# A change to a kernel

A Trainium2 kernel in raw Bass for eight cores. Each change is traced through the code before it is run; then its result is given, and at the end why.

## The inputs

From the reference program:

~~~python
kernel_name = 'mk_macaron_d1_jaxref_1024_57edb3'
def setup_inputs(seed: int = 0):
    np.random.seed(seed)
    _w = jnp.asarray
    def _L0_attn_setup():
        import jax, jax.numpy as jnp
        import numpy as np
        MAX_DIST = 8
        GUIDANCE_WEIGHT = 0.4
        EPS_MAG = 1e-06
        EPS_COS = 1e-08
        EPS_WSUM = 1e-08
        key = jax.random.key(seed)
        k1, k2 = jax.random.split(key)
        embeddings = jax.random.normal(k1, (4, 2048, 1024), dtype=jnp.float32)
        guidance_trajectories = jax.random.normal(k2, (512, 1024), dtype=jnp.float32)
        return {'embeddings': embeddings, 'guidance_trajectories': guidance_trajectories}
    _L0_attn_in = _L0_attn_setup()
    def _L0_ffn_setup():
        import jax, jax.numpy as jnp
        import numpy as np
        EPS = 1e-08
        def _ternary_linear(x, w):
            alpha = jnp.mean(jnp.abs(w))
            w_t = jnp.sign(w) * (jnp.abs(w) > 0.5 * alpha).astype(w.dtype)
            w_q = w + jax.lax.stop_gradient(w_t - w)
            d = x.shape[-1]
            rms = jnp.sqrt(jnp.sum(x * x, axis=-1, keepdims=True)) / jnp.sqrt(jnp.asarray(d, x.dtype))
            x_norm = x / (rms + EPS)
            return jnp.einsum('bsd,fd->bsf', x_norm, w_q)
        key = jax.random.key(seed)
        k1, k2, k3 = jax.random.split(key, 3)
        d_model, d_ff = (1024, 4096)
        B, S = (4, 4096)
        x = jax.random.normal(k1, (B, S, d_model), dtype=jnp.float32)
        w_up = jax.random.normal(k2, (d_ff, d_model), dtype=jnp.float32) * 0.02
        w_down = jax.random.normal(k3, (d_model, d_ff), dtype=jnp.float32) * 0.02
        return {'x': x, 'w_up': w_up, 'w_down': w_down}
    _L0_ffn_in = _L0_ffn_setup()
    _d = {
        "L0_attn_embeddings": _L0_attn_in["embeddings"],
        "L0_attn_guidance_trajectories": _L0_attn_in["guidance_trajectories"],
        "L0_ffn_w_up": _L0_ffn_in["w_up"],
        "L0_ffn_w_down": _L0_ffn_in["w_down"],
    }
    _x0 = _d["L0_attn_embeddings"]
    _d["L0_attn_embeddings"] = jax.random.normal(jax.random.fold_in(jax.random.key(seed), 1), (8, 4096, 1024), dtype=_x0.dtype)
    del _x0
    return _d
~~~

## The kernel

This version passes the check below.

~~~python
import numpy as np
import concourse.bass as bass
import concourse.mybir as mybir
from concourse.bass_utils import run_bass_kernel_spmd
F32 = mybir.dt.float32
BF16 = mybir.dt.bfloat16
FP8 = mybir.dt.float8e4
AF = mybir.ActivationFunctionType
ALU = mybir.AluOpType
AX = mybir.AxisListType
S, D, G, F = 4096, 1024, 512, 4096
NCORE = 8
B = 256
DT, FT, GT = D // 128, F // 128, G // 128
NP = FT // 2
NQ = DT // 2
def wait(e, sem, value):
    if value > 0:
        e.wait_ge(sem, value)
def build(T=S):
    NB = T // B
    nc = bass.Bass("TRN2", target_bir_lowering=False)
    x_hbm = nc.dram_tensor("xT", [D, T], F32, kind="ExternalInput").ap()
    out_hbm = nc.dram_tensor("out", [D, T], F32, kind="ExternalOutput").ap()
    guid_hbm = nc.dram_tensor("guid", [G, D], F32, kind="ExternalInput").ap()
    guidT_hbm = nc.dram_tensor("guidT", [D, G], F32, kind="ExternalInput").ap()
    wup_hbm = nc.dram_tensor("wupT", [D, F], F32, kind="ExternalInput").ap()
    wdn_hbm = nc.dram_tensor("wdnT", [F, D], F32, kind="ExternalInput").ap()
    x_blk = x_hbm.rearrange("(t p) n -> p t n", p=128)
    out_blk = out_hbm.rearrange("(t p) n -> p t n", p=128)
    wup_v = wup_hbm.rearrange("(t p) f -> p t f", p=128)
    wdn_v = wdn_hbm.rearrange("(t p) d -> p t d", p=128)
    ARENA = 212544
    base, _ = nc.bump_sbuf(ARENA)
    off = [0]
    offs = {}
    def sb(name, cols, dtype, at=None):
        nbytes = cols * mybir.dt.size(dtype)
        if at is None:
            off[0] = (off[0] + 31) // 32 * 32
            at = off[0]
            off[0] += nbytes
        offs[name] = at
        return nc.alloc_sbuf_tensor_at(name, [128, cols], dtype, offset=base + at).ap()
    def tiles(ap, n):
        return ap.rearrange("p (t n) -> p t n", t=n)
    w8u = tiles(sb("w8u", DT * F, FP8), DT)
    w8d = tiles(sb("w8d", FT * D, FP8), FT)
    gsTf = sb("gsT", DT * G, F32)
    gsT = tiles(gsTf, DT)
    gd = tiles(sb("gd", GT * D, F32), GT)
    xn_h = sb("xn_h", DT * B, BF16)
    xn_l = sb("xn_l", DT * B, BF16)
    g_h = tiles(sb("g_h", FT * B, BF16), FT)
    g_l = tiles(sb("g_l", FT * B, BF16), FT)
    X = [sb(f"X{i}", DT * B, F32) for i in range(2)]
    cb = sb("cb", DT * B, F32)
    sq = sb("sq", DT * B, F32)
    dl = sb("dl", DT * B, F32)
    QTf = sb("QT", GT * B, F32, at=offs["dl"])
    QT = tiles(QTf, GT)
    YW = B + 8
    lnf = sb("ln", DT * YW, F32)
    ln = tiles(lnf, DT)
    P = [sb(f"P{i}", G, F32) for i in range(2)]
    gsq = sb("gsq", DT * G, F32, at=offs["g_h"])
    acc = sb("acc", 2 * B, F32)
    sA = sb("sA", B, F32)
    sB = sb("sB", B, F32)
    g32 = [sb(f"g32_{i}", 2 * B, F32) for i in range(2)]
    tern = sb("tern", 4096, FP8, at=offs["g32_0"])
    fA = sb("fA", B, F32)
    fB = sb("fB", B, F32)
    sS = sb("sS", B, F32)
    mg = sb("mg", B, F32)
    t2w = sb("t2w", YW, F32)
    t2k = sb("t2k", 7, F32)
    al = sb("al", B, F32)
    iw = sb("iw", B, F32)
    ones = sb("ones", 128, F32)
    bandC = sb("bandC", 128, F32)
    bandC0 = sb("bandC0", 128, F32)
    bandP = sb("bandP", 8, F32)
    bcs = [sb(f"bcs{i}", 128, F32) for i in range(2)]
    bps = [sb(f"bps{i}", 8, F32) for i in range(2)]
    qc = sb("qc", GT * 7, F32)
    lnc = sb("lnc", DT, F32)
    yc = sb("yc", DT * 7, F32)
    j8 = sb("j8", 8, F32)
    s8 = sb("s8", 8, F32)
    eps5 = sb("eps5", 1, F32)
    tiny = sb("tiny", 1, F32)
    wsum = sb("wsum", 128, F32)
    thr = sb("thr", 4, F32)
    cols = {n: sb(n, 2, F32) for n in ("mgc", "t2c", "imc", "anc", "rc", "mx", "nb", "sm", "be")}
    assert off[0] <= ARENA, f"SBUF over budget: {off[0]}"
    STG = offs["gsT"]
    stage = [sb(f"stage{i}", 4096, F32, at=STG + 16384 * i) for i in range(8)]
    assert STG + 8 * 16384 <= offs["g32_0"]
    junk = sb("junk", 4096, BF16, at=offs["w8d"])
    bank = [nc.alloc_psum_tensor(f"bank{i}", [128, 512], F32).ap() for i in range(8)]
    M, O, ST, SIM, IB = bank[0:2], bank[2:4], bank[4], bank[5:7], bank[7]
    INF = [IB, SIM[0], SIM[1], IB]
    FIRST = 29
    def sem(name):
        return nc.alloc_semaphore(name)
    s_const, s_band = sem("constants_made"), sem("bands_masked")
    s_wu = [sem(f"wup_piece_{i}") for i in range(8)]
    s_wd = [sem(f"wdn_piece_{i}") for i in range(8)]
    s_guid, s_guidT = sem("guid_loaded"), sem("guidT_loaded")
    s_cb, s_res = sem("x_loaded_for_norm"), [sem(f"x_loaded_residual_{i}") for i in range(2)]
    s_out = [sem(f"out_stored_{i}") for i in range(2)]
    s_ramp, s_abs, s_absd = sem("ramps_scaled"), sem("wup_abs_sums"), sem("wdn_abs_sums")
    s_th, s_thp, s_tu, s_td = sem("threshold_steps"), sem("threshold_spread"), sem("wup_ternary"), sem("wdn_ternary")
    s_gsq, s_gt, s_gn, s_grt, s_gi, s_gs = (sem("guid_squares"), sem("guid_square_tree"), sem("guid_norms_pe"),
                                           sem("guid_norm_root"), sem("guid_inverse"), sem("guid_scaled"))
    s_mm1, s_mm2, s_ssq = sem("first_matmul_pair"), sem("second_matmul_pair"), sem("gelu_square_sums")
    s_gelu, s_gsqr, s_rt = sem("gelu_pair"), sem("gelu_squared_pair"), sem("gelu_rms_root")
    s_hi, s_lo, s_acc = sem("gelu_high_pair"), sem("gelu_low_pair"), sem("gelu_square_added")
    s_sc, s_evm, s_x = sem("out_scale_steps"), sem("out_scaled_pair"), sem("residual_added_pair")
    s_xn, s_xh, s_xl = sem("rows_normalised"), sem("rows_high"), sem("rows_low")
    s_t1, s_m1, s_c1, s_q1, s_u1, s_v1, s_r1, s_a1 = (
        sem("n1_row_tree"), sem("n1_mean_pe"), sem("n1_centred"), sem("n1_squared"), sem("n1_square_tree"),
        sem("n1_var_pe"), sem("n1_roots"), sem("n1_scale_steps"))
    s_t2, s_m2, s_c2, s_q2, s_u2, s_v2, s_r2, s_a2 = (
        sem("n2_row_tree"), sem("n2_mean_pe"), sem("n2_centred"), sem("n2_squared"), sem("n2_square_tree"),
        sem("n2_var_pe"), sem("n2_roots"), sem("n2_scale_steps"))
    s_ta, s_ma, s_ca, s_qa, s_ua, s_va, s_ra, s_aa = (
        sem("na_row_tree"), sem("na_mean_pe"), sem("na_centred"), sem("na_squared"), sem("na_square_tree"),
        sem("na_var_pe"), sem("na_root"), sem("na_scale"))
    s_ln, s_lnc, s_dl, s_dq, s_ud, s_mag = (sem("ln_rows"), sem("ln_carried"), sem("steps_taken"),
                                           sem("steps_squared"), sem("step_square_tree"), sem("magnitudes_pe"))
    s_mr, s_th2 = sem("magnitude_roots"), sem("magnitude_tanh")
    s_tk = sem("tanh_carried")
    s_al, s_cc, s_y, s_yc, s_u, s_iw = (sem("alpha_steps"), sem("column_steps"), sem("weighted_steps"),
                                        sem("weighted_carried"), sem("window_sums"), sem("weight_sums"))
    s_sim, s_mx, s_nb, s_exp, s_rs, s_be, s_bd = (sem("sims_tile"), sem("sims_max"), sem("sims_bias"), sem("exp_tile"),
                                                  sem("exp_inverse"), sem("beta"), sem("band_scaled"))
    s_qt, s_qe, s_qf, s_inf, s_ie, s_iv = (sem("q_tile"), sem("q_evacuated"), sem("q_carried"), sem("influence_pair"),
                                          sem("influence_steps"), sem("attention_added"))
    def f1(b):
        return 0 if b == 0 else 2 * b - 1
    def f2(b):
        return 2 * b + 2 if b < NB - 1 else 2 * NB - 1
    def pairs(x):
        return x.rearrange("p (t n) -> p t n", t=2)
    def wide(x, n):
        return x.unsqueeze(1).to_broadcast([128, n, B])
    def sync_prog(e):
        for g in range(8):
            e.dma_start(out=tiles(stage[g], DT), in_=wup_v[:, :, g * 512:(g + 1) * 512]).then_inc(s_wu[g], 16)
        for g in range(8):
            e.wait_ge(s_tu, 2 * g + 2)
            e.dma_start(out=tiles(stage[g], 4), in_=wdn_v[:, 4 * g:4 * g + 4, :]).then_inc(s_wd[g], 16)
        e.wait_ge(s_td, 16)
        e.dma_start(out=tiles(cb, DT), in_=x_blk[:, :, 0:B]).then_inc(s_cb, 16)
        e.dma_start(out=gsT, in_=guidT_hbm.rearrange("(t p) g -> p t g", p=128)).then_inc(s_guidT, 16)
        e.dma_start(out=gd, in_=guid_hbm.rearrange("(t p) d -> p t d", p=128)).then_inc(s_guid, 16)
        for i in range(-1, NB):
            if i + 1 < NB:
                b = i + 1
                if b >= 2:
                    e.wait_ge(s_out[b % 2], 16 * (b // 2))
                e.dma_start(out=tiles(X[b % 2], DT),
                            in_=x_blk[:, :, b * B:(b + 1) * B]).then_inc(s_res[b % 2], 16)
            if i + 2 < NB:
                b = i + 2
                e.wait_ge(s_xl, f1(b - 1) + 1)
                e.dma_start(out=tiles(cb, DT), in_=x_blk[:, :, b * B:(b + 1) * B]).then_inc(s_cb, 16)
            if i >= 0:
                e.wait_ge(s_x, 4 * f2(i) + 4)
                e.dma_start(out=out_blk[:, :, i * B:(i + 1) * B], in_=tiles(X[i % 2], DT)).then_inc(s_out[i % 2], 16)
        for k in range(2):
            e.wait_ge(s_out[k], 16 * ((NB + 1 - k) // 2))
    def gpsimd_prog(e):
        e.memset(ones, 1.0 / D).then_inc(s_const, 1)
        e.memset(eps5, 1e-5).then_inc(s_const, 1)
        e.memset(tiny, 1e-30).then_inc(s_const, 1)
        e.iota(bandC, pattern=[[-1, 128]], base=7, channel_multiplier=1,
               allow_small_or_imprecise_dtypes=True).then_inc(s_const, 1)
        e.iota(bandP, pattern=[[-1, 8]], base=-121, channel_multiplier=1,
               allow_small_or_imprecise_dtypes=True).then_inc(s_const, 1)
        e.iota(j8, pattern=[[0, 8]], base=-1, channel_multiplier=1,
               allow_small_or_imprecise_dtypes=True).then_inc(s_const, 1)
        e.iota(s8, pattern=[[1, 8]], base=-1, channel_multiplier=0,
               allow_small_or_imprecise_dtypes=True).then_inc(s_const, 1)
        e.wait_ge(s_ramp, 3)
        e.affine_select(out=bandC, in_=bandC, pattern=[[-1, 128]], compare_op=ALU.is_ge, fill=0.0,
                        base=7, channel_multiplier=1).then_inc(s_band, 1)
        e.wait_ge(s_band, 1)
        e.affine_select(out=bandC, in_=bandC, pattern=[[1, 128]], compare_op=ALU.is_ge, fill=0.0,
                        base=0, channel_multiplier=-1).then_inc(s_band, 1)
        e.wait_ge(s_ramp, 6)
        e.affine_select(out=bandP, in_=bandP, pattern=[[-1, 8]], compare_op=ALU.is_ge, fill=0.0,
                        base=-121, channel_multiplier=1).then_inc(s_band, 1)
        e.wait_ge(s_ramp, 11)
        e.affine_select(out=j8, in_=j8, pattern=[[0, 8]], compare_op=ALU.is_ge, fill=0.0,
                        base=-1, channel_multiplier=1).then_inc(s_band, 1)
        e.wait_ge(s_band, 4)
        e.affine_select(out=j8, in_=j8, pattern=[[1, 8]], compare_op=ALU.is_ge, fill=0.0,
                        base=0, channel_multiplier=-1).then_inc(s_band, 1)
        e.wait_ge(s_ramp, 12)
        e.affine_select(out=bandC0, in_=bandC0, pattern=[[0, 128]], compare_op=ALU.is_ge, fill=0.0,
                        base=-1, channel_multiplier=1).then_inc(s_band, 1)
    def vector_prog(e):
        n = 0
        for t, made in ((bandC, 4), (bandP, 5)):
            e.wait_ge(s_const, made)
            e.tensor_scalar_mul(t, t, 0.9).then_inc(s_ramp, 1)
            e.wait_ge(s_ramp, n + 1)
            e.tensor_scalar_mul(t, t, 1.0 / 7.0).then_inc(s_ramp, 1)
            e.wait_ge(s_ramp, n + 2)
            e.tensor_scalar_add(t, t, 0.1).then_inc(s_ramp, 1)
            n += 3
        e.wait_ge(s_const, 7)
        e.tensor_scalar_max(s8, s8, 1.0).then_inc(s_ramp, 1)
        e.wait_ge(s_ramp, 7)
        e.reciprocal(s8, s8).then_inc(s_ramp, 1)
        e.tensor_scalar_mul(j8, j8, 0.9).then_inc(s_ramp, 1)
        e.wait_ge(s_ramp, 9)
        e.tensor_mul(j8, j8, s8).then_inc(s_ramp, 1)
        e.wait_ge(s_ramp, 10)
        e.tensor_scalar_add(j8, j8, 0.1).then_inc(s_ramp, 1)
        e.wait_ge(s_band, 2)
        e.tensor_copy(bandC0, bandC).then_inc(s_ramp, 1)
        e.wait_ge(s_band, 6)
        e.tensor_copy(bandC0[:, 0:8], j8).then_inc(s_ramp, 1)
        def threshold(k, n):
            e.tensor_reduce(thr[:, 0:1], wsum[:, 64 * k:64 * k + 64], AX.X, ALU.add).then_inc(s_th, 1)
            e.wait_ge(s_thp, k + 1)
            e.tensor_scalar_mul(thr[:, 1:2], ST[:, 0:1], 0.5 * D / float(F * D)).then_inc(s_th, 1)
            e.wait_ge(s_th, n + 2)
            e.tensor_scalar_mul(thr[:, 2:3], thr[:, 1:2], -1.0).then_inc(s_th, 1)
            e.wait_ge(s_th, n + 3)
        def ternary(g, src, dst, done):
            wait(e, done, 2 * g)
            e.tensor_scalar(tern, src, thr[:, 2:3], None, ALU.is_lt, saturate=False).then_inc(done, 1)
            e.wait_ge(done, 2 * g + 1)
            n_t = dst.shape[1]
            e.scalar_tensor_tensor(dst, tiles(src, n_t), thr[:, 1:2], tiles(tern, n_t),
                                   ALU.is_gt, ALU.subtract, saturate=False).then_inc(done, 1)
        for g in range(8):
            e.wait_ge(s_wu[g], 16)
            e.tensor_reduce(wsum[:, 8 * g:8 * g + 8], tiles(stage[g], 8), AX.X, ALU.add,
                            apply_absolute_value=True).then_inc(s_abs, 1)
        e.wait_ge(s_abs, 8)
        threshold(0, 0)
        for g in range(8):
            ternary(g, stage[g], w8u[:, :, g * 512:(g + 1) * 512], s_tu)
        e.wait_ge(s_absd, 64)
        threshold(1, 3)
        for g in range(8):
            ternary(g, stage[g], w8d[:, 4 * g:4 * g + 4, :], s_td)
        def tree(dst, src, done, n):
            e.tensor_add(dst[:, 0:4 * B], src[:, 0:4 * B], src[:, 4 * B:8 * B]).then_inc(done, 1)
            e.wait_ge(done, n + 1)
            e.tensor_add(dst[:, 0:2 * B], dst[:, 0:2 * B], dst[:, 2 * B:4 * B]).then_inc(done, 1)
            e.wait_ge(done, n + 2)
            e.tensor_add(dst[:, 0:B], dst[:, 0:B], dst[:, B:2 * B]).then_inc(done, 1)
        def to_rows(f, c, scale, s_scale, v):
            e.wait_ge(s_scale, v)
            e.tensor_mul(tiles(c, DT), tiles(c, DT), wide(scale, DT)).then_inc(s_xn, 1)
            e.wait_ge(s_xn, f + 1)
            wait(e, s_mm1, 16 * f)
            e.tensor_copy(xn_h, c).then_inc(s_xh, 1)
            e.wait_ge(s_xh, f + 1)
            e.tensor_sub(xn_l, c, xn_h).then_inc(s_xl, 1)
        def rms_scale(a, b, s_root, s_a, n):
            e.wait_ge(s_root, n + 2)
            e.scalar_tensor_tensor(a, b, 1e-8, a, ALU.mult, ALU.add).then_inc(s_a, 1)
            e.wait_ge(s_a, n + 1)
            e.reciprocal(a, a).then_inc(s_a, 1)
        def ffn_pair(f, p):
            k = 16 * f + p
            g = g32[p % 2]
            e.wait_ge(s_gelu, k + 1)
            wait(e, s_mm2, 4 * f)
            gh = g_h[:, 2 * p:2 * p + 2, :]
            gl = g_l[:, 2 * p:2 * p + 2, :]
            e.tensor_copy(gh, pairs(g)).then_inc(s_hi, 1)
            e.wait_ge(s_hi, k + 1)
            e.tensor_sub(gl, pairs(g), gh).then_inc(s_lo, 1)
            e.wait_ge(s_gsqr, k + 1)
            if p == 0:
                wait(e, s_ssq, f)
                e.tensor_copy(acc, g).then_inc(s_acc, 1)
            else:
                e.wait_ge(s_acc, k)
                e.tensor_add(acc, acc, g).then_inc(s_acc, 1)
        def ffn_scale(f):
            e.wait_ge(s_rt, f + 1)
            wait(e, s_x, 4 * f)
            e.tensor_scalar_add(sS, sS, 2e-8).then_inc(s_sc, 1)
            e.wait_ge(s_sc, 2 * f + 1)
            e.reciprocal(sS, sS).then_inc(s_sc, 1)
        def ffn_out(f, q, x, res):
            e.wait_ge(s_mm2, 4 * f + q + 1)
            if q == 0:
                e.wait_ge(s_sc, 2 * f + 2)
                if res is not None:
                    e.wait_ge(*res)
            o = O[q % 2]
            e.tensor_mul(pairs(o), pairs(o), wide(sS, 2)).then_inc(s_evm, 1)
            e.wait_ge(s_evm, 4 * f + q + 1)
            xs = x[:, 2 * q * B:(2 * q + 2) * B]
            e.tensor_add(xs, o, xs).then_inc(s_x, 1)
        def n1_mean(b):
            e.wait_ge(s_cb, 16 * (b + 1))
            if b >= 2:
                e.wait_ge(s_u, 8 * (b - 1))
            if b == 2:
                e.wait_ge(s_ie, FIRST)
            wait(e, s_v1, b)
            tree(lnf, cb, s_t1, 3 * b)
        def n1_centre(b):
            e.wait_ge(s_m1, b + 1)
            m = (SIM[0] if b >= 2 else ST)[:, 0:B]
            e.tensor_sub(tiles(cb, DT), tiles(cb, DT), wide(m, DT)).then_inc(s_c1, 1)
        def n1_var(b):
            e.wait_ge(s_q1, b + 1)
            tree(lnf, lnf, s_u1, 3 * b)
        def n1_rows(b):
            rms_scale(fA, fB, s_r1, s_a1, 2 * b)
            to_rows(f1(b), cb, fA, s_a1, 2 * b + 2)
        def n2_mean(b):
            e.wait_ge(s_iv, 4 * b + 4)
            tree(sq, X[b % 2], s_t2, 3 * b)
        def n2_centre(b):
            e.wait_ge(s_m2, b + 1)
            e.wait_ge(s_inf, 4 * b + 4)
            e.tensor_sub(tiles(dl, DT), tiles(X[b % 2], DT), wide(ST[:, 0:B], DT)).then_inc(s_c2, 1)
        def n2_var(b):
            e.wait_ge(s_q2, b + 1)
            tree(sq, sq, s_u2, 3 * b)
        def n2_rows(b):
            rms_scale(sA, sB, s_r2, s_a2, 2 * b)
            to_rows(f2(b), dl, sA, s_a2, 2 * b + 2)
        def na_mean(b):
            e.wait_ge(s_x, 4 * f1(b) + 4)
            wait(e, s_v2, b)
            tree(sq, X[b % 2], s_ta, 3 * b)
        def na_centre(b):
            e.wait_ge(s_ma, b + 1)
            e.wait_ge(s_v1, min(b + 2, NB))
            e.tensor_sub(ln[:, :, 1:B + 1], tiles(X[b % 2], DT), wide(ST[:, 0:B], DT)).then_inc(s_ca, 1)
        def na_var(b):
            e.wait_ge(s_qa, b + 1)
            tree(sq, sq, s_ua, 3 * b)
        def na_rows(b):
            e.wait_ge(s_ra, b + 1)
            e.reciprocal(sB, sB).then_inc(s_aa, 1)
            e.wait_ge(s_aa, b + 1)
            e.tensor_mul(ln[:, :, 1:B + 1], ln[:, :, 1:B + 1], wide(sB, DT)).then_inc(s_ln, 1)
        def na_steps(b):
            e.wait_ge(s_ln, b + 1)
            before = lnc.unsqueeze(2) if b else ln[:, :, 1:2]
            e.tensor_copy(ln[:, :, 0:1], before).then_inc(s_lnc, 1)
            e.wait_ge(s_lnc, 2 * b + 1)
            e.tensor_copy(lnc.unsqueeze(2), ln[:, :, B:B + 1]).then_inc(s_lnc, 1)
            e.tensor_sub(tiles(dl, DT), ln[:, :, 1:B + 1], ln[:, :, 0:B]).then_inc(s_dl, 1)
        def na_mag(b):
            e.wait_ge(s_dq, b + 1)
            tree(sq, sq, s_ud, 3 * b)
        def at_alpha(b):
            e.wait_ge(s_mr, 2 * b + 1)
            e.reciprocal(al, mg).then_inc(s_al, 1)
            e.wait_ge(s_th2, 2 * b + 1)
            e.wait_ge(s_al, 3 * b + 1)
            e.tensor_mul(al, al, t2w[:, 7:B + 7]).then_inc(s_al, 1)
            e.wait_ge(s_al, 3 * b + 2)
            e.scalar_tensor_tensor(al, mg, 1e-6, al, ALU.is_gt, ALU.mult).then_inc(s_al, 1)
        def at_columns(b):
            c, n = cols, 6 * b
            e.wait_ge(s_mr, 2 * b + 2)
            e.reciprocal(c["imc"], c["mgc"]).then_inc(s_cc, 1)
            e.wait_ge(s_cc, n + 1)
            e.tensor_mul(c["anc"], c["mgc"], c["imc"]).then_inc(s_cc, 1)
            e.wait_ge(s_cc, n + 2)
            e.tensor_scalar(c["anc"], c["anc"], 1e-8, 0.5, ALU.max, ALU.mult).then_inc(s_cc, 1)
            e.wait_ge(s_cc, n + 3)
            e.reciprocal(c["anc"], c["anc"]).then_inc(s_cc, 1)
            e.wait_ge(s_cc, n + 4)
            e.tensor_mul(c["rc"], c["imc"], c["anc"]).then_inc(s_cc, 1)
            e.wait_ge(s_cc, n + 5)
            e.scalar_tensor_tensor(c["rc"], c["mgc"], 1e-6, c["rc"], ALU.is_gt, ALU.mult).then_inc(s_cc, 1)
        def at_max(b, k):
            t = 2 * b + k
            e.wait_ge(s_sim, t + 1)
            e.reduce_max(cols["mx"][:, k:k + 1], SIM[k], AX.X).then_inc(s_mx, 1)
            e.wait_ge(s_mx, t + 1)
            e.wait_ge(s_cc, 6 * b + 6)
            e.scalar_tensor_tensor(cols["nb"][:, k:k + 1], cols["rc"][:, k:k + 1], -1.0, cols["mx"][:, k:k + 1],
                                   ALU.mult, ALU.mult).then_inc(s_nb, 1)
        def at_beta(b, k):
            t = 2 * b + k
            sl = slice(k, k + 1)
            e.wait_ge(s_exp, t + 1)
            e.reciprocal(cols["sm"][:, sl], cols["sm"][:, sl]).then_inc(s_rs, 1)
            e.wait_ge(s_rs, t + 1)
            e.scalar_tensor_tensor(cols["be"][:, sl], cols["t2c"][:, sl], 0.4, cols["sm"][:, sl],
                                   ALU.mult, ALU.mult).then_inc(s_be, 1)
            e.wait_ge(s_be, t + 1)
            if t >= 2:
                e.wait_ge(s_qt, t - 1)
            e.tensor_scalar(bcs[k], bandC0 if t == 0 else bandC, cols["be"][:, sl], None, ALU.mult)
            e.tensor_scalar(bps[k], bandP, cols["be"][:, sl], None, ALU.mult).then_inc(s_bd, 1)
        def at_weighted(b):
            y = ln
            e.wait_ge(s_al, 3 * b + 3)
            e.tensor_mul(y[:, :, 7:B + 7], tiles(dl, DT), wide(al, DT)).then_inc(s_y, 1)
            if b:
                e.wait_ge(s_yc, 2 * b)
                e.tensor_copy(y[:, :, 0:7], tiles(yc, DT)).then_inc(s_yc, 1)
                e.wait_ge(s_tk, 2 * b)
                e.tensor_copy(t2w[:, 0:7], t2k).then_inc(s_tk, 1)
            else:
                e.memset(y[:, :, 0:7], 0.0).then_inc(s_yc, 1)
                e.memset(t2w[:, 0:7], 0.0).then_inc(s_tk, 1)
            e.wait_ge(s_y, b + 1)
            e.wait_ge(s_yc, 2 * b + 1)
            e.tensor_copy(tiles(yc, DT), y[:, :, B:B + 7]).then_inc(s_yc, 1)
        W = [0.1 + 0.9 * k / 7.0 for k in range(8)]
        def at_window(b, ks):
            y, u = ln, tiles(sq, DT)
            for k in ks:
                src = y[:, :, k:k + B]
                if k == 0:
                    e.wait_ge(s_yc, 2 * b + 2)
                    e.wait_ge(s_mag, b + 1)
                    e.tensor_scalar(u, src, 0.6 * W[0], None, ALU.mult).then_inc(s_u, 1)
                else:
                    e.wait_ge(s_u, 8 * b + k)
                    e.scalar_tensor_tensor(u, src, 0.6 * W[k], u, ALU.mult, ALU.add).then_inc(s_u, 1)
        def at_first_window():
            y, u = ln, tiles(sq, DT)
            e.wait_ge(s_u, 8)
            e.memset(u[:, :, 0:8], 0.0).then_inc(s_ie, 1)
            n = 1
            for p in range(1, 8):
                for j in range(1, p + 1):
                    c = 0.1 + 0.9 * (j - 1) / max(p - 1, 1)
                    e.wait_ge(s_ie, n)
                    e.scalar_tensor_tensor(u[:, :, p:p + 1], y[:, :, 7 + j:8 + j], 0.6 * c, u[:, :, p:p + 1],
                                           ALU.mult, ALU.add).then_inc(s_ie, 1)
                    n += 1
            return n
        NW = 10
        def at_weights(b):
            n = b * NW + (29 if b else 0)
            e.wait_ge(s_th2, 2 * b + 1)
            e.wait_ge(s_tk, 2 * b + 1)
            e.tensor_copy(t2k, t2w[:, B:B + 7]).then_inc(s_tk, 1)
            for k in range(8):
                src = t2w[:, k:k + B]
                if k == 0:
                    e.wait_ge(s_yc, 2 * b + 2)
                    wait(e, s_iv, 4 * b)
                    e.tensor_scalar(iw, src, W[0], None, ALU.mult).then_inc(s_iw, 1)
                else:
                    e.wait_ge(s_iw, n)
                    e.scalar_tensor_tensor(iw, src, W[k], iw, ALU.mult, ALU.add).then_inc(s_iw, 1)
                n += 1
            if b == 0:
                e.wait_ge(s_iw, n)
                e.memset(iw[:, 0:8], 0.0).then_inc(s_iw, 1)
                n += 1
                for p in range(1, 8):
                    for j in range(1, p + 1):
                        c = 0.1 + 0.9 * (j - 1) / max(p - 1, 1)
                        e.wait_ge(s_iw, n)
                        e.scalar_tensor_tensor(iw[:, p:p + 1], t2w[:, 7 + j:8 + j], c, iw[:, p:p + 1],
                                               ALU.mult, ALU.add).then_inc(s_iw, 1)
                        n += 1
            e.wait_ge(s_iw, n)
            e.tensor_scalar_max(iw, iw, 1e-8).then_inc(s_iw, 1)
            e.wait_ge(s_iw, n + 1)
            e.reciprocal(iw, iw).then_inc(s_iw, 1)
        def iw_done(b):
            return (b + 1) * NW + 29
        def q_carry(b):
            e.wait_ge(s_qe, 2 * b + 2)
            k = tiles(ST[:, 0:56], 2)
            if b:
                e.wait_ge(s_qf, 3 * b)
                e.tensor_add(QT[:, :, 0:7], QT[:, :, 0:7], tiles(qc, GT)).then_inc(s_qf, 1)
            else:
                e.tensor_copy(QT[:, :, 0:7], QT[:, :, 0:7]).then_inc(s_qf, 1)
            e.tensor_add(QT[:, :, 128:135], QT[:, :, 128:135], tiles(k[:, 0, :], GT)).then_inc(s_qf, 1)
            e.wait_ge(s_qf, 3 * b + 1)
            e.tensor_copy(qc, k[:, 1, :]).then_inc(s_qf, 1)
        def at_out(b, q):
            n = FIRST + 8 * b + 2 * q
            sl = slice(2 * q * B, (2 * q + 2) * B)
            e.wait_ge(s_inf, 4 * b + q + 1)
            if q == 0:
                e.wait_ge(s_u, 8 * b + 8)
                e.wait_ge(s_iw, iw_done(b))
                e.wait_ge(s_ie, FIRST)
            e.tensor_add(sq[:, sl], INF[q], sq[:, sl]).then_inc(s_ie, 1)
            e.wait_ge(s_ie, n + 1)
            e.tensor_mul(tiles(sq[:, sl], 2), tiles(sq[:, sl], 2), wide(iw, 2)).then_inc(s_ie, 1)
            e.wait_ge(s_ie, n + 2)
            e.tensor_add(X[b % 2][:, sl], X[b % 2][:, sl], sq[:, sl]).then_inc(s_iv, 1)
        e.wait_ge(s_td, 16)
        n1_mean(0)
        n1_centre(0)
        n1_var(0)
        n1_rows(0)
        e.wait_ge(s_gsq, 1)
        e.tensor_add(gsq[:, 0:2048], gsq[:, 0:2048], gsq[:, 2048:4096]).then_inc(s_gt, 1)
        e.wait_ge(s_gt, 1)
        e.tensor_add(gsq[:, 0:1024], gsq[:, 0:1024], gsq[:, 1024:2048]).then_inc(s_gt, 1)
        e.wait_ge(s_gt, 2)
        e.tensor_add(gsq[:, 0:512], gsq[:, 0:512], gsq[:, 512:1024]).then_inc(s_gt, 1)
        e.wait_ge(s_grt, 1)
        e.tensor_scalar_max(gsq[:, 512:1024], gsq[:, 512:1024], 1e-8).then_inc(s_gi, 1)
        e.wait_ge(s_gi, 1)
        e.reciprocal(gsq[:, 512:1024], gsq[:, 512:1024]).then_inc(s_gi, 1)
        e.wait_ge(s_gi, 2)
        e.tensor_mul(gsT, gsT, gsq[:, 512:1024].unsqueeze(1).to_broadcast([128, DT, G])).then_inc(s_gs, 1)
        for i in range(-1, NB):
            nx, n1 = i + 1 < NB, i + 2 < NB
            f = f1(i + 1)
            for p in range(NP):
                if nx:
                    ffn_pair(f, p)
                if i >= 0:
                    if p == 2:
                        q_carry(i)
                    if p in (5, 7, 9, 11):
                        at_out(i, (p - 5) // 2)
                    if p == 13:
                        n2_mean(i)
            if i >= 0:
                n2_centre(i)
            if n1:
                n1_mean(i + 2)
            if i >= 0:
                n2_var(i)
            if nx:
                b = i + 1
                ffn_scale(f)
                res = (s_res[b % 2], 16 * (b // 2 + 1))
                ffn_out(f, 0, X[b % 2], res)
            if n1:
                n1_centre(i + 2)
            if i >= 0:
                n2_rows(i)
            if nx:
                ffn_out(f, 1, X[b % 2], None)
            if n1:
                n1_var(i + 2)
            if nx:
                ffn_out(f, 2, X[b % 2], None)
                ffn_out(f, 3, X[b % 2], None)
            f = f2(i)
            for p in range(NP):
                if i >= 0:
                    ffn_pair(f, p)
                if nx:
                    if p == 0:
                        na_mean(i + 1)
                    if p == 3:
                        na_centre(i + 1)
                    if p == 6:
                        na_var(i + 1)
                    if p == 10:
                        na_rows(i + 1)
                    if p == 11:
                        na_steps(i + 1)
                    if p == 14:
                        na_mag(i + 1)
            if n1:
                n1_rows(i + 2)
            if i >= 0:
                ffn_scale(f)
                ffn_out(f, 0, X[i % 2], None)
            if nx:
                at_columns(i + 1)
                at_alpha(i + 1)
                at_weighted(i + 1)
                at_max(i + 1, 0)
                at_window(i + 1, (0, 1))
            if i >= 0:
                ffn_out(f, 1, X[i % 2], None)
            if nx:
                at_window(i + 1, (2, 3))
                at_beta(i + 1, 0)
                at_max(i + 1, 1)
                at_window(i + 1, (4, 5))
            if i >= 0:
                ffn_out(f, 2, X[i % 2], None)
            if nx:
                at_beta(i + 1, 1)
                at_window(i + 1, (6, 7))
                if i + 1 == 0:
                    at_first_window()
                at_weights(i + 1)
            if i >= 0:
                ffn_out(f, 3, X[i % 2], None)
    def scalar_prog(e):
        for g in range(8):
            e.wait_ge(s_wd[g], 16)
            for h in range(8):
                wait(e, s_absd, 8 * g + h - 7)
                e.activation(junk[:, 512 * h:512 * h + 512], stage[g][:, 512 * h:512 * h + 512], AF.Abs,
                             accum_out=wsum[:, 64 + 8 * g + h:65 + 8 * g + h]).then_inc(s_absd, 1)
        def square(dst, src, done):
            e.activation(dst, src, AF.Square).then_inc(done, 1)
        def roots(psum, s_pe, v, a, b, done):
            e.wait_ge(s_pe, v)
            e.activation(a, psum, AF.Sqrt, bias=tiny).then_inc(done, 1)
            e.activation(b, psum, AF.Sqrt, bias=eps5).then_inc(done, 1)
        def n1_square(b):
            e.wait_ge(s_c1, b + 1)
            square(lnf[:, 0:DT * B], cb, s_q1)
        def n1_roots(b):
            if b:
                e.wait_ge(s_a1, 2 * b)
                e.wait_ge(s_xn, f1(b - 1) + 1)
            roots((SIM[1] if b >= 2 else ST)[:, 0:B], s_v1, b + 1, fA, fB, s_r1)
        def ffn_pair(f, p):
            k = 16 * f + p
            e.wait_ge(s_mm1, k + 1)
            wait(e, s_acc, k - 1)
            e.activation(g32[p % 2], M[p % 2], AF.Gelu).then_inc(s_gelu, 1)
            e.wait_ge(s_gelu, k + 1)
            e.wait_ge(s_lo, k + 1)
            square(g32[p % 2], g32[p % 2], s_gsqr)
        def ffn_root(f):
            e.wait_ge(s_ssq, f + 1)
            wait(e, s_evm, 4 * f)
            e.activation(sS, IB[:, 0:B], AF.Sqrt, bias=tiny).then_inc(s_rt, 1)
        e.wait_ge(s_const, 7)
        n1_square(0)
        n1_roots(0)
        e.wait_ge(s_guidT, 16)
        square(gsq, gsTf, s_gsq)
        e.wait_ge(s_gn, 1)
        e.activation(gsq[:, 512:1024], IB, AF.Sqrt, bias=tiny, scale=float(D)).then_inc(s_grt, 1)
        for i in range(-1, NB):
            nx, n1 = i + 1 < NB, i + 2 < NB
            f = f1(i + 1)
            for p in range(NP):
                if nx:
                    ffn_pair(f, p)
                if i >= 0 and p == 2:
                    for k in range(2):
                        e.wait_ge(s_qt, 2 * i + k + 1)
                        e.copy(QT[:, :, 128 * k:128 * k + 128], tiles(SIM[k], GT)).then_inc(s_qe, 1)
            if i >= 0:
                e.wait_ge(s_c2, i + 1)
                square(sq, dl, s_q2)
            if nx:
                ffn_root(f)
            if i >= 0:
                if i >= 1:
                    e.wait_ge(s_xn, f2(i - 1) + 1)
                e.wait_ge(s_ln, i + 1)
                roots(ST[:, 0:B], s_v2, i + 1, sA, sB, s_r2)
            if n1:
                n1_square(i + 2)
                n1_roots(i + 2)
            f = f2(i)
            for p in range(NP):
                if i >= 0:
                    ffn_pair(f, p)
                if nx:
                    b = i + 1
                    if p == 5:
                        e.wait_ge(s_ca, b + 1)
                        e.activation(tiles(sq, DT), ln[:, :, 1:B + 1], AF.Square).then_inc(s_qa, 1)
                    if p == 9:
                        e.wait_ge(s_va, b + 1)
                        wait(e, s_a2, 2 * b)
                        e.activation(sB, ST[:, 0:B], AF.Sqrt, bias=eps5).then_inc(s_ra, 1)
                    if p == 13:
                        e.wait_ge(s_dl, b + 1)
                        square(sq, dl, s_dq)
            if i >= 0:
                ffn_root(f)
            if nx:
                b = i + 1
                e.wait_ge(s_mag, b + 1)
                wait(e, s_al, 3 * b)
                e.activation(mg, ST[:, 0:B], AF.Sqrt, bias=tiny, scale=float(D)).then_inc(s_mr, 1)
                wait(e, s_nb, 2 * b)
                e.activation(cols["mgc"], ST[:, B:B + 2], AF.Sqrt, bias=tiny, scale=float(D)).then_inc(s_mr, 1)
                e.wait_ge(s_mr, 2 * b + 2)
                if b:
                    e.wait_ge(s_iw, iw_kept(b))
                e.activation(t2w[:, 7:B + 7], mg, AF.Tanh, scale=2.0).then_inc(s_th2, 1)
                wait(e, s_be, 2 * b)
                e.activation(cols["t2c"], cols["mgc"], AF.Tanh, scale=2.0).then_inc(s_th2, 1)
                for k in range(2):
                    t = 2 * b + k
                    e.wait_ge(s_nb, t + 1)
                    e.wait_ge(s_sim, t + 1)
                    wait(e, s_qt, t - 1)
                    e.activation(P[k], SIM[k], AF.Exp, scale=cols["rc"][:, k:k + 1], bias=cols["nb"][:, k:k + 1],
                                 accum_out=cols["sm"][:, k:k + 1]).then_inc(s_exp, 1)
    def iw_kept(b):
        return b * 10 + 29
    def tensor_prog(e):
        def spread(out, src, done):
            e.matmul(out, ones, src, start=True, stop=True).then_inc(done, 1)
        e.wait_ge(s_const, 1)
        e.wait_ge(s_th, 1)
        spread(ST[:, 0:1], thr[:, 0:1], s_thp)
        e.wait_ge(s_th, 4)
        spread(ST[:, 0:1], thr[:, 0:1], s_thp)
        e.wait_ge(s_th, 6)
        def n1_mean(b):
            e.wait_ge(s_t1, 3 * b + 3)
            if b >= 2:
                e.wait_ge(s_ie, FIRST + 8 * (b - 2) + 3)
            else:
                wait(e, s_r1, 2 * b)
            spread((SIM[0] if b >= 2 else ST)[:, 0:B], lnf[:, 0:B], s_m1)
        def n1_var(b):
            e.wait_ge(s_u1, 3 * b + 3)
            if b >= 2:
                e.wait_ge(s_ie, FIRST + 8 * (b - 2) + 5)
            spread((SIM[1] if b >= 2 else ST)[:, 0:B], lnf[:, 0:B], s_v1)
        def ffn_pair(f, p):
            k = 16 * f + p
            if p == 0:
                e.wait_ge(s_xl, f + 1)
            wait(e, s_gelu, k - 1)
            for h in range(2):
                ft = 2 * p + h
                out = M[p % 2][:, h * B:(h + 1) * B]
                for t in range(DT):
                    w = w8u[:, t, ft * 128:(ft + 1) * 128]
                    e.matmul(out, w, xn_h[:, t * B:(t + 1) * B], start=(t == 0), stop=False)
                    inst = e.matmul(out, w, xn_l[:, t * B:(t + 1) * B], start=False, stop=(t == DT - 1))
            inst.then_inc(s_mm1, 1)
        def ffn_quarter(f, q):
            wait(e, s_x, 4 * f + q - 1)
            for h in range(2):
                t = 2 * q + h
                out = O[q % 2][:, h * B:(h + 1) * B]
                for ft in range(FT):
                    if q == 0 and h == 0:
                        if ft == 0:
                            e.wait_ge(s_lo, 16 * f + 12)
                        elif ft >= 24 and ft % 2 == 0:
                            e.wait_ge(s_lo, 16 * f + ft // 2 + 1)
                    w = w8d[:, ft, t * 128:(t + 1) * 128]
                    e.matmul(out, w, g_h[:, ft, :], start=(ft == 0), stop=False)
                    inst = e.matmul(out, w, g_l[:, ft, :], start=False, stop=(ft == FT - 1))
                if q == 0 and h == 0:
                    e.wait_ge(s_acc, 16 * f + 16)
                    if f:
                        e.wait_ge(s_rt, f)
                    if f % 2:
                        e.wait_ge(s_ie, FIRST + 8 * (f // 2) + 7)
                    e.matmul(IB[:, 0:B], ones, acc[:, 0:B], start=True, stop=False)
                    e.matmul(IB[:, 0:B], ones, acc[:, B:2 * B], start=False, stop=True).then_inc(s_ssq, 1)
            inst.then_inc(s_mm2, 1)
        def sims(b, k):
            e.wait_ge(s_dl, b + 1)
            if b == 0:
                e.wait_ge(s_gs, 1)
            if b:
                e.wait_ge(s_ie, FIRST + 8 * (b - 1) + 5)
            if b + 1 < NB:
                if b >= 1:
                    e.wait_ge(s_c1, b + 2)
                    e.wait_ge(s_r1, 2 * b + 4)
            for t in range(DT):
                inst = e.matmul(SIM[k], dl[:, t * B + k * 128:t * B + k * 128 + 128], gsT[:, t, :],
                                start=(t == 0), stop=(t == DT - 1))
            inst.then_inc(s_sim, 1)
        def q_tile(b, k):
            e.wait_ge(s_bd, 2 * b + k + 1)
            e.wait_ge(s_exp, 2 * b + k + 1)
            if k == 0:
                e.wait_ge(s_mr, 2 * b + 2)
                wait(e, s_qf, 3 * b)
            for gt in range(GT):
                w = P[k][:, gt * 128:(gt + 1) * 128]
                e.matmul(SIM[k][:, gt * 128:(gt + 1) * 128], w, bcs[k], start=True, stop=True)
                inst = e.matmul(ST[:, 28 * k + 7 * gt:28 * k + 7 * gt + 7], w, bps[k][:, 0:7], start=True, stop=True)
            inst.then_inc(s_qt, 1)
        def influence(b, q):
            if q == 0:
                e.wait_ge(s_qf, 3 * b + 3)
                e.wait_ge(s_guid, 16)
                e.wait_ge(s_rt, 2 * b + 1)
            if q == 3:
                e.wait_ge(s_ie, FIRST + 8 * b + 1)
            for h in range(2):
                t = 2 * q + h
                for gt in range(GT):
                    inst = e.matmul(INF[q][:, h * B:(h + 1) * B], gd[:, gt, t * 128:(t + 1) * 128], QT[:, gt, :],
                                    start=(gt == 0), stop=(gt == GT - 1))
            inst.then_inc(s_inf, 1)
        n1_mean(0)
        n1_var(0)
        e.wait_ge(s_gt, 3)
        spread(IB, gsq[:, 0:512], s_gn)
        e.wait_ge(s_grt, 1)
        for i in range(-1, NB):
            nx, n1 = i + 1 < NB, i + 2 < NB
            f = f1(i + 1)
            for p in range(NP):
                if nx:
                    ffn_pair(f, p)
                if i >= 0:
                    if p == 1:
                        q_tile(i, 0)
                        q_tile(i, 1)
                    if p in (4, 6, 8, 10):
                        influence(i, (p - 4) // 2)
            if i >= 0:
                e.wait_ge(s_t2, 3 * i + 3)
                e.wait_ge(s_qf, 3 * i + 3)
                spread(ST[:, 0:B], sq[:, 0:B], s_m2)
            if nx:
                ffn_quarter(f, 0)
            if n1:
                n1_mean(i + 2)
            if i >= 0:
                e.wait_ge(s_u2, 3 * i + 3)
                e.wait_ge(s_c2, i + 1)
                spread(ST[:, 0:B], sq[:, 0:B], s_v2)
            if nx:
                ffn_quarter(f, 1)
                ffn_quarter(f, 2)
            if n1:
                n1_var(i + 2)
            if nx:
                ffn_quarter(f, 3)
            f = f2(i)
            for p in range(NP):
                if i >= 0:
                    ffn_pair(f, p)
                if nx:
                    b = i + 1
                    if p == 2:
                        e.wait_ge(s_ta, 3 * b + 3)
                        wait(e, s_r2, 2 * b)
                        if b < 2:
                            e.wait_ge(s_r1, 2 * min(b + 2, NB))
                        spread(ST[:, 0:B], sq[:, 0:B], s_ma)
                    if p == 8:
                        e.wait_ge(s_ua, 3 * b + 3)
                        e.wait_ge(s_ca, b + 1)
                        spread(ST[:, 0:B], sq[:, 0:B], s_va)
            if i >= 0:
                ffn_quarter(f, 0)
            if nx:
                b = i + 1
                e.wait_ge(s_ud, 3 * b + 3)
                e.wait_ge(s_ra, b + 1)
                e.matmul(ST[:, 0:B], ones, sq[:, 0:B], start=True, stop=True)
                e.matmul(ST[:, B:B + 1], sq[:, 0:128], ones[:, 0:1], start=True, stop=True)
                e.matmul(ST[:, B + 1:B + 2], sq[:, 128:256], ones[:, 0:1], start=True,
                         stop=True).then_inc(s_mag, 1)
                sims(i + 1, 0)
            if i >= 0:
                ffn_quarter(f, 1)
            if nx:
                sims(i + 1, 1)
            if i >= 0:
                ffn_quarter(f, 2)
                ffn_quarter(f, 3)
    with nc.Block() as block:
        block.sync(sync_prog)
        block.gpsimd(gpsimd_prog)
        block.scalar(scalar_prog)
        block.vector(vector_prog)
        block.tensor(tensor_prog)
    return nc
def kernel(L0_attn_embeddings, L0_attn_guidance_trajectories, L0_ffn_w_up,
           L0_ffn_w_down):
    x = np.asarray(L0_attn_embeddings, dtype=np.float32)
    guid = np.ascontiguousarray(np.asarray(L0_attn_guidance_trajectories, dtype=np.float32))
    wup = np.asarray(L0_ffn_w_up, dtype=np.float32)
    wdn = np.asarray(L0_ffn_w_down, dtype=np.float32)
    nc = build(S)
    shared = {"guid": guid, "guidT": np.ascontiguousarray(guid.T), "wupT": np.ascontiguousarray(wup.T),
              "wdnT": np.ascontiguousarray(wdn.T)}
    in_maps = [{"xT": np.ascontiguousarray(x[b].T), **shared} for b in range(NCORE)]
    res = run_bass_kernel_spmd(nc, in_maps, core_ids=list(range(NCORE)))
    return np.stack([np.ascontiguousarray(res.results[b]["out"].T) for b in range(NCORE)], axis=0)
~~~

## The check

Each version is built for the chip and then run in the instruction-level simulator with its race detector on. The run must end, and the outputs must be finite and agree with the reference within bounds. A version can fail by a data race, a semaphore race, a deadlock, NaN or inf, wrong values, a read of memory that it has not written, or a refusal by the build. The simulator fills memory that was never written with NaN and refuses most reads of bytes that still belong to an earlier tile.

## Change 1, to the kernel above

~~~diff
--- before.py
+++ after.py
@@ -78,11 +78,10 @@
     al = sb("al", B, F32)
     iw = sb("iw", B, F32)
     ones = sb("ones", 128, F32)
-    bandC = sb("bandC", 128, F32)
-    bandC0 = sb("bandC0", 128, F32)
-    bandP = sb("bandP", 8, F32)
-    bcs = [sb(f"bcs{i}", 128, F32) for i in range(2)]
-    bps = [sb(f"bps{i}", 8, F32) for i in range(2)]
+    band = sb("band", 136, F32)
+    bandC, bandP = band[:, 0:128], band[:, 128:136]
+    band0 = sb("band0", 136, F32)
+    bs = [sb(f"bs{i}", 136, F32) for i in range(2)]
     qc = sb("qc", GT * 7, F32)
     lnc = sb("lnc", DT, F32)
     yc = sb("yc", DT * 7, F32)
@@ -100,6 +99,7 @@
     junk = sb("junk", 4096, BF16, at=offs["w8d"])
     bank = [nc.alloc_psum_tensor(f"bank{i}", [128, 512], F32).ap() for i in range(8)]
     M, O, ST, SIM, IB = bank[0:2], bank[2:4], bank[4], bank[5:7], bank[7]
+    NC = 135
     INF = [IB, SIM[0], SIM[1], IB]
     FIRST = 29
     def sem(name):
@@ -200,7 +200,7 @@
         e.affine_select(out=j8, in_=j8, pattern=[[1, 8]], compare_op=ALU.is_ge, fill=0.0,
                         base=0, channel_multiplier=-1).then_inc(s_band, 1)
         e.wait_ge(s_ramp, 12)
-        e.affine_select(out=bandC0, in_=bandC0, pattern=[[0, 128]], compare_op=ALU.is_ge, fill=0.0,
+        e.affine_select(out=band0, in_=band0, pattern=[[0, 136]], compare_op=ALU.is_ge, fill=0.0,
                         base=-1, channel_multiplier=1).then_inc(s_band, 1)
     def vector_prog(e):
         n = 0
@@ -221,10 +221,10 @@
         e.tensor_mul(j8, j8, s8).then_inc(s_ramp, 1)
         e.wait_ge(s_ramp, 10)
         e.tensor_scalar_add(j8, j8, 0.1).then_inc(s_ramp, 1)
-        e.wait_ge(s_band, 2)
-        e.tensor_copy(bandC0, bandC).then_inc(s_ramp, 1)
-        e.wait_ge(s_band, 6)
-        e.tensor_copy(bandC0[:, 0:8], j8).then_inc(s_ramp, 1)
+        e.wait_ge(s_band, 3)
+        e.tensor_copy(band0, band).then_inc(s_ramp, 1)
+        e.wait_ge(s_band, 5)
+        e.tensor_copy(band0[:, 0:8], j8).then_inc(s_ramp, 1)
         def threshold(k, n):
             e.tensor_reduce(thr[:, 0:1], wsum[:, 64 * k:64 * k + 64], AX.X, ALU.add).then_inc(s_th, 1)
             e.wait_ge(s_thp, k + 1)
@@ -402,8 +402,7 @@
             e.wait_ge(s_be, t + 1)
             if t >= 2:
                 e.wait_ge(s_qt, t - 1)
-            e.tensor_scalar(bcs[k], bandC0 if t == 0 else bandC, cols["be"][:, sl], None, ALU.mult)
-            e.tensor_scalar(bps[k], bandP, cols["be"][:, sl], None, ALU.mult).then_inc(s_bd, 1)
+            e.tensor_scalar(bs[k], band0 if t == 0 else band, cols["be"][:, sl], None, ALU.mult).then_inc(s_bd, 1)
         def at_weighted(b):
             y = ln
             e.wait_ge(s_al, 3 * b + 3)
@@ -479,15 +478,18 @@
             return (b + 1) * NW + 29
         def q_carry(b):
             e.wait_ge(s_qe, 2 * b + 2)
-            k = tiles(ST[:, 0:56], 2)
+            near = [tiles(SIM[k][:, 0:3 * NC], 3)[:, :, 128:135] for k in range(2)]
+            last = [ST[:, k * NC + 128:k * NC + 135] for k in range(2)]
             if b:
                 e.wait_ge(s_qf, 3 * b)
                 e.tensor_add(QT[:, :, 0:7], QT[:, :, 0:7], tiles(qc, GT)).then_inc(s_qf, 1)
             else:
                 e.tensor_copy(QT[:, :, 0:7], QT[:, :, 0:7]).then_inc(s_qf, 1)
-            e.tensor_add(QT[:, :, 128:135], QT[:, :, 128:135], tiles(k[:, 0, :], GT)).then_inc(s_qf, 1)
+            e.tensor_add(QT[:, 0:3, 128:135], QT[:, 0:3, 128:135], near[0])
+            e.tensor_add(QT[:, 3, 128:135], QT[:, 3, 128:135], last[0]).then_inc(s_qf, 1)
             e.wait_ge(s_qf, 3 * b + 1)
-            e.tensor_copy(qc, k[:, 1, :]).then_inc(s_qf, 1)
+            e.tensor_copy(tiles(qc, GT)[:, 0:3, :], near[1])
+            e.tensor_copy(qc[:, 21:28], last[1]).then_inc(s_qf, 1)
         def at_out(b, q):
             n = FIRST + 8 * b + 2 * q
             sl = slice(2 * q * B, (2 * q + 2) * B)
@@ -647,7 +649,8 @@
                 if i >= 0 and p == 2:
                     for k in range(2):
                         e.wait_ge(s_qt, 2 * i + k + 1)
-                        e.copy(QT[:, :, 128 * k:128 * k + 128], tiles(SIM[k], GT)).then_inc(s_qe, 1)
+                        e.copy(QT[:, 0:3, 128 * k:128 * k + 128], tiles(SIM[k][:, 0:3 * NC], 3)[:, :, 0:128])
+                        e.copy(QT[:, 3, 128 * k:128 * k + 128], ST[:, k * NC:k * NC + 128]).then_inc(s_qe, 1)
             if i >= 0:
                 e.wait_ge(s_c2, i + 1)
                 square(sq, dl, s_q2)
@@ -779,9 +782,8 @@
                 e.wait_ge(s_mr, 2 * b + 2)
                 wait(e, s_qf, 3 * b)
             for gt in range(GT):
-                w = P[k][:, gt * 128:(gt + 1) * 128]
-                e.matmul(SIM[k][:, gt * 128:(gt + 1) * 128], w, bcs[k], start=True, stop=True)
-                inst = e.matmul(ST[:, 28 * k + 7 * gt:28 * k + 7 * gt + 7], w, bps[k][:, 0:7], start=True, stop=True)
+                out = SIM[k][:, gt * NC:(gt + 1) * NC] if gt < 3 else ST[:, k * NC:(k + 1) * NC]
+                inst = e.matmul(out, P[k][:, gt * 128:(gt + 1) * 128], bs[k][:, 0:NC], start=True, stop=True)
             inst.then_inc(s_qt, 1)
         def influence(b, q):
             if q == 0:
~~~

### Trace

1. The diff, hunk by hunk.
 - Allocations: `bandC`, `bandP` become views of `band` (136 columns); `bandC0` becomes `band0`; `bcs`/`bps` become `bs[0..1]`, 136 columns each.
 - `NC = 135` is added.
 - GpSimd: the last `affine_select` now covers all 136 columns of `band0`.
 - Vector set-up: the waits before the two `band0` copies change from `s_band` 2 and 6 to 3 and 5.
 - `at_beta`: two `tensor_scalar` become one, into `bs[k]`.
 - `q_carry`: carry columns now come from `SIM[k]` (gt 0 to 2) and from `ST` (gt 3).
 - Scalar: each `s_qe` step is two copies, one from `SIM[k]` and one from `ST`.
 - `q_tile`: four matmuls of 135 columns, three into `SIM[k]` and one into `ST`.

2. Space. Up to and including `g_l` the arena holds 139264 bytes. X, cb, sq and dl bring it to 180224, ln to 188672, P to 192768, acc to 194816, sA/sB to 196864, g32 to 200960, and fA, fB, sS, mg to 205056. t2w ends at 206112; t2k, padded, ends at 206144; al, iw and ones reach 208704. The four new tensors of 544 bytes reach 210880 (previously 210848). qc, padded, reaches 211008; lnc 211040; yc 211264; j8 and s8 211328; eps5 and tiny, padded, 211392; wsum 211904; thr, padded, 211936. Nine `cols` at 32-byte steps end at 212200. The limit is 212544, so `assert off[0] <= ARENA` holds.

3. Who writes `band` and `band0`? GpSimd iotas fill `bandC` (columns 0 to 127, `s_const` 4) and `bandP` (128 to 135, `s_const` 5). All 136 columns are written. The vector engine scales each, giving `s_ramp` 1 to 6; s8 and j8 give 7 to 11.

4. Set-up counts of `s_band`. GpSimd after `s_ramp` 3 makes `s_band` 1 and 2 (`bandC` masks). After `s_ramp` 6 comes 3 (`bandP` mask). After `s_ramp` 11 come 4 and 5 (the two `j8` masks). After `s_ramp` 12 comes 6 (the `band0` partition-0 mask).
 The new `e.wait_ge(s_band, 3)` before `e.tensor_copy(band0, band)` therefore covers both halves of `band`. It needs only `s_ramp` 6, which the vector engine has already posted, so there is no deadlock. This wait closes.

5. Is the second copy ordered? The vector engine runs `e.tensor_copy(band0, band).then_inc(s_ramp, 1)`, which makes `s_ramp` 12. It then passes `e.wait_ge(s_band, 5)` and writes `band0[:, 0:8]` from `j8`. Value 5 says that both j8 masks are done, so the read of `j8` is safe.
 GpSimd, released by `e.wait_ge(s_ramp, 12)`, reads and writes `band0` in place over all 136 columns and then posts value 6. The vector copy does not wait for 6, and the select waits for 12, not 13. Both touch `band0[:, 0:8]` on all 128 partitions, on two different engines, with no edge between them.
 In the previous version `e.wait_ge(s_band, 6)` was that edge. Here a select that has read the old columns can write them back over the j8 values. The two writes, and the select's read against the copy's write, are unordered: a data race in set-up.

6. Would the order be implied elsewhere? The first later wait by the vector engine on GpSimd work would have to cover `s_band` 6; no printed line waits on `s_band` at 6 any more. `s_ramp` 13 is waited for nowhere. Nothing closes the gap, and a later matmul reading `bs[0]` built from `band0` lacks any wait on the select as well: `at_beta(0, 0)` reads `band0` on the vector engine with no wait for value 6 either.

7. `at_beta`: one multiply over 136 columns writes `bs[k]`, with the scalar `be` already guarded by `s_be`. Reuse at t ≥ 2 waits `s_qt` t−1, after the matmuls that read `bs[k]` two tiles before. The single increment of `s_bd` keeps the count 2b+k+1. This closes.

8. `q_tile` shapes. In `SIM[k]` the outputs are columns 0:135, 135:270 and 270:405, inside 512. In `ST` they are 0:135 for k=0 and 135:270 for k=1. Each output stays in one bank, and each matmul is start and stop by itself, so the cleared written-bits of the bank harm no open group. For b=0 the wait `s_mr` 2 covers the reads of the magnitudes in `ST` columns 0 to 257; `s_exp` covers the exponent's read of `SIM[k]`. Operands are fp32 on both sides. Legal.

9. Is the `ST` bank shared by two engines now? PE issues `q_tile(i, 0)` and then `q_tile(i, 1)` at p == 1. The second waits `s_bd` 2i+2 and `s_exp` 2i+2; neither depends on the ScalarE copies. ScalarE at p == 2 waits `s_qt` 2i+1, which the first tile alone satisfies, then reads `SIM[0]` and next `ST[:, 0:128]`.
 The fourth matmul of `q_tile(i, 1)` writes `ST[:, 135:270]`, the same bank and all four quadrants, and only the program order of PE places it. For i=0: `s_qt` 1 releases the copies while PE is in tile 1 on its way to `s_qt` 2. Nothing orders the ScalarE read of bank 4 against this PE write. The Trainium skill (PSUM) states that two engines on one bank and quadrant collide even at disjoint columns, and that the hardware does not arbitrate. Previously ScalarE read only `SIM[k]` here, and `ST` was read by the vector engine after both tiles. This is a second unordered pair.

10. `q_carry`. `s_qe` 2b+2 follows the last ScalarE copy, so the vector reads of `SIM` and `ST` follow both `s_qt` values. `near[k]` is 3 by 7 at column 128 of each 135 group; `last[k]` is `ST` 128:135 and 263:270. These are the carry columns of gt 0 to 2 and gt 3. The two adds touch disjoint parts of QT from the first one (columns 0:7 against 128:135). `influence` waits `s_qf` 3b+3 before overwriting `SIM` or reading QT, and `spread(ST[:, 0:B], …, s_m2)` waits the same. One vector input is in PSUM per instruction. Counts remain three per block. This closes.

11. Weighing. Space, shapes and counts hold, and no wait is unreachable. At least two unordered pairs stand: the `band0[:, 0:8]` copy against the GpSimd mask, present on every schedule because no semaphore links them, and met in set-up; and the `ST` read by ScalarE against the second tile's write, met later in the first attention block. Both are of the same kind, and the `band0` one comes first. The forecast is a data race.

Verdict before the run: it fails with a data race (chance of passing: 3 in 100).

### Result

The version failed with a data race.

~~~text
RaceCondition: Single-core race (core 0)
WRITE(band0_77) without proper synchronization with prior op WRITE(band0_77) which is Pool instruction #17, but this WRITE is only synchronized with Pool instructions through #16.
Prior Instruction I-252 :  PL TensorScalarAffineSelect out=[dt.float32@band0_77_set:[[136, 128], [1, 136]]] in=[R[Pool_zero], dt.float32@band0_77_set:[[136, 128], [1, 136]]] base=-1 pattern=[[0, 136]] channel_multiplier=1 compare_op=AluOpType.is_ge fill_value=nan  update:S[bands_masked]++1
Current Instruction I-4289 : DVE TensorCopy out=[dt.float32@band0_77_set:[[136, 128], [1, 8]]] in=[dt.float32@j8_83_set:[[8, 128], [1, 8]]]  update:S[ramps_scaled]++1
~~~

## Trying a fix

Step 5 found this: prior I-252 is Pool instruction #17, the 136-column `band0` mask posting `s_band` 6; current I-4289 is the vector j8 copy, synchronized only through Pool #16. It must wait for 6. Step 9's separate `ST` overlap needs both `q_tile` completions before ScalarE reads.

~~~diff
--- before.py
+++ after.py
@@ -224,5 +224,5 @@
         e.wait_ge(s_band, 3)
         e.tensor_copy(band0, band).then_inc(s_ramp, 1)
-        e.wait_ge(s_band, 5)
+        e.wait_ge(s_band, 6)
         e.tensor_copy(band0[:, 0:8], j8).then_inc(s_ramp, 1)
         def threshold(k, n):
@@ -649,5 +649,5 @@
                 if i >= 0 and p == 2:
                     for k in range(2):
-                        e.wait_ge(s_qt, 2 * i + k + 1)
+                        e.wait_ge(s_qt, 2 * i + 2)
                         e.copy(QT[:, 0:3, 128 * k:128 * k + 128], tiles(SIM[k][:, 0:3 * NC], 3)[:, :, 0:128])
                         e.copy(QT[:, 3, 128 * k:128 * k + 128], ST[:, k * NC:k * NC + 128]).then_inc(s_qe, 1)
~~~

Value 6 follows the mask, which needs only `s_ramp` 12, already posted by the first copy, so no cycle forms. `s_qt` 2i+2 puts every ScalarE read after both tiles; the second tile needs `s_bd` and `s_exp` counts from the preceding iteration, not these copies. Space and counts stay unchanged. The remaining risk is an unseen fault in the new strided PSUM reads or unincremented paired instructions, which looks small. Chance of passing: 90 in 100.

The patched version passed the check.

The run confirms that value 6 and the `s_qt` wait together pass; it tested neither hunk alone, and the patched version was not run on a chip. The first hunk cures the reported race. The second changes the order in the last block alone: elsewhere `ffn_pair(f, 2)` already puts the copies after both tiles. There it orders the `ST` pair, whose columns do not overlap but share a bank and its quadrants, and it gives up the copy from `SIM[0]` beside the second tile, since a wait before the `ST` copy would do.

## Why change 1 failed

The deciding rule, from the message, is that a write must be synchronized with an earlier overlapping write on another engine. That 5 does not cover the select is counted from the code. Before the change `e.wait_ge(s_band, 6)` kept the same pair apart on `bandC0`.

A chip can be harmed too (not run). The Trainium skill calls the engines unsynchronized, and a select that read columns 0 to 7 before the copy may write the old band values back over `j8`.

The trace in hindsight. Step 5 decided it: it names the copy, the select, the eight columns and the missing count of 6. Step 9 is false for i=0, and for every block but the last, where it says that nothing orders the `ST` read: at p == 2 ScalarE first runs `ffn_pair(f, 2)`, whose `e.wait_ge(s_mm1, k + 1)` is met only by a PE matmul issued after all of `q_tile(i, 1)`, and matmuls complete in program order. Step 11 is false for the same reason where it places that pair in the first attention block.

Step 9's second fault, ScalarE reading `ST[:, 0:128]` while the fourth matmul of `q_tile(i, 1)` may write `ST[:, 135:270]`, is not named by the message and was not run alone. The code and the PSUM page support it in the last block alone (i = NB - 1), where `nx` is false and ScalarE runs no `ffn_pair` before the copies.

To carry over. When a wait on a shared counting semaphore is lowered, list which instruction posts each count and check that this wait, or another edge, still orders every earlier conflicting access to the bytes written next, and not just the write of the operand being read.
